# A change to a kernel

A Trainium2 kernel in Tile. Each change is traced through the code before it is run; then its result is given, and at the end why.

## The inputs

The reference program's inputs, by name, type and shape:

~~~text
x: float32 [4, 192, 128, 128]
L0_conv_w_qkv: float32 [768, 192, 1, 1]
L0_conv_w_dw: float32 [768, 1, 3, 3]
L0_conv_w_proj: float32 [192, 192, 1, 1]
L0_conv_w_fc1: float32 [12, 192, 1, 1]
L0_conv_b_fc1: float32 [12]
L0_conv_w_fc2: float32 [192, 12, 1, 1]
L0_conv_b_fc2: float32 [192]
L0_conv_temperature: float32 [8, 1, 1]
L1_conv_pos_w: float32 [192, 1, 3, 3]
L1_conv_pos_b: float32 [192]
L1_conv_qkv_w: float32 [576, 192]
L1_conv_proj_w: float32 [192, 192]
~~~

## The kernel

This version passes the check below.

~~~python
from contextlib import ExitStack
import concourse.bass as bass
import concourse.tile as tile
from concourse import mybir
from concourse._compat import with_exitstack
F32 = mybir.dt.float32
BF16 = mybir.dt.bfloat16
AF = mybir.ActivationFunctionType
ALU = mybir.AluOpType
AX = mybir.AxisListType
B, C, H, W = 4, 192, 128, 128
HEADS0 = 8
CH0 = C // HEADS0
RED = 12
NPX = H * W
HALF = 96
G = 64
NG = 3
RB = 4
NB = H // RB
PX = RB * W
RING = 12
RING_K, RING_V = 16, 20
NT = 9
HD1 = 32
NS = NG * NT * 4
GT = NT * 4
QR = 28
def segments(row, n=RB):
    out, done = [], 0
    while done < n:
        slot = (row + done) % RING
        length = min(n - done, RING - slot)
        out.append((slot, length, done))
        done += length
    return out
def dwconv_taps(nc, out, ring, w, row, start):
    slot = row % RING
    start(out, ring[:, slot : slot + RB, 1 : W + 1])
    for t in range(NT):
        if t == 4:
            continue
        dy, dx = t // 3 - 1, t % 3
        for slot, n, o in segments(row + dy):
            nc.vector.scalar_tensor_tensor(
                out[:, o : o + n, :],
                ring[:, slot : slot + n, dx : dx + W],
                w[:, t : t + 1],
                out[:, o : o + n, :],
                ALU.mult,
                ALU.add,
            )
def rows3(t):
    return t.rearrange("p (r w) -> p r w", w=W)
@with_exitstack
def channel_attention_then_dilated_attention(ctx: ExitStack, tc: tile.TileContext, d, out: bass.AP):
    nc = tc.nc
    x = d["x"]
    const = ctx.enter_context(tc.tile_pool(name="const", bufs=1))
    dram = ctx.enter_context(tc.tile_pool(name="dram", bufs=1, space=bass.MemoryType.DRAM))
    def load(pool, name):
        t = pool.tile(list(d[name].shape), d[name].dtype, tag=name, name=name)
        nc.sync.dma_start(t, d[name])
        return t
    wp1 = load(const, "wp1")
    mix1, mix2, biases = [], [], []
    for b in range(B):
        mix1.append(const.tile([128, C], F32, tag=f"mix1{b}", name=f"mix1{b}"))
        mix2.append(const.tile([128, C], F32, tag=f"mix2{b}", name=f"mix2{b}"))
        nc.sync.dma_start(mix2[b][0:G], d["wp2"])
    for p in range(B // 2):
        biases.append(const.tile([128, NG], F32, tag=f"bias{p}", name=f"bias{p}"))
    qk_dram = dram.tile([B, 2 * C, H, W], F32, tag="qk_dram", name="qk_dram")
    v_dram = dram.tile([B, C, H, W], F32, tag="v_dram", name="v_dram")
    mix_dram = dram.tile([B, C, C], F32, tag="mix_dram", name="mix_dram")
    project(tc, d, x, load, qk_dram, v_dram, biases)
    channel_attention(tc, d, load, qk_dram, mix_dram, mix1, mix2)
    second_pass(tc, d, x, load, wp1, mix1, mix2, biases, v_dram, out)
def project(tc, d, x, load, qk_dram, v_dram, biases):
    nc = tc.nc
    with ExitStack() as ctx:
        wts = ctx.enter_context(tc.tile_pool(name="p1w", bufs=1))
        rings = ctx.enter_context(tc.tile_pool(name="p1r", bufs=1))
        xs_p = ctx.enter_context(tc.tile_pool(name="p1x", bufs=4))
        u_p = ctx.enter_context(tc.tile_pool(name="p1u", bufs=4))
        v_p = ctx.enter_context(tc.tile_pool(name="p1v", bufs=6))
        junk_p = ctx.enter_context(tc.tile_pool(name="p1j", bufs=2))
        st = ctx.enter_context(tc.tile_pool(name="p1s", bufs=2))
        ps_u = ctx.enter_context(tc.tile_pool(name="p1pu", bufs=6, space=bass.MemoryType.PSUM))
        ps_g = ctx.enter_context(tc.tile_pool(name="p1pg", bufs=2, space=bass.MemoryType.PSUM))
        wx, wx2, dwv = load(wts, "wx"), load(wts, "wx2"), load(wts, "dwv")
        wl, wl2, dwl = load(wts, "wl"), load(wts, "wl2"), load(wts, "dwl")
        wprojI, wprojT = load(wts, "eye"), load(wts, "wprojT")
        fc1T, bfc1, fc2T, bfc2 = (load(wts, n) for n in ("fc1T", "bfc1", "fc2T", "bfc2"))
        nc.vector.tensor_add(wprojI, wprojI, wprojT)
        ring = rings.tile([128, 3, RING, W + 2], F32, tag="ring", name="ring")
        nc.gpsimd.memset(ring, 0.0)
        for p in range(B // 2):
            im0 = 2 * p
            xsum = st.tile([128, 3, NB], F32, tag="xsum", name=f"xsum{p}")
            xcol = st.tile([128, 3, 2, H], F32, tag="xcol", name=f"xcol{p}")
            xrow = st.tile([128, 3, 3], F32, tag="xrow", name=f"xrow{p}")
            nc.gpsimd.memset(xrow, 0.0)
            if p:
                nc.gpsimd.memset(ring[:, :, RING - 1, :], 0.0)
            for i in range(NB + 1):
                if i < NB:
                    rows = slice(i * RB, (i + 1) * RB)
                    xt = xs_p.tile([128, 3, PX], F32, tag="xt", name=f"xt{p}_{i}")
                    nc.sync.dma_start(
                        xt[:, 0:2, :], x[im0 : im0 + 2, 0:128, rows, :].rearrange("b c h w -> c b (h w)")
                    )
                    for im in range(2):
                        nc.sync.dma_start(
                            xt[im * G : (im + 1) * G, 2, :], x[im0 + im, 128:C, rows, :].rearrange("c h w -> c (h w)")
                        )
                    slot = i * RB % RING
                    us = [u_p.tile([128, 3, PX], F32, tag="us", name=f"us{p}_{i}_{im}") for im in range(2)]
                    for mt in range(3):
                        cols = slice(mt * 128, (mt + 1) * 128)
                        pus = [ps_u.tile([128, PX], F32, tag="pu", name=f"pu{p}_{i}_{mt}_{im}") for im in range(2)]
                        for im in range(2):
                            nc.tensor.matmul(pus[im], wx[:, cols], xt[:, im, :], start=True, stop=False)
                        for im in range(2):
                            half = slice(im * G, (im + 1) * G)
                            nc.tensor.matmul(pus[im], wx2[half, cols], xt[half, 2, :], start=False, stop=True)
                        for im in range(2):
                            nc.scalar.copy(us[im][:, mt, :], pus[im])
                    for im in range(2):
                        nc.sync.dma_start(
                            qk_dram[im0 + im, :, rows, :].rearrange("(m c) h w -> c m (h w)", c=128), us[im]
                        )
                    pus = [ps_u.tile([128, PX], F32, tag="pu", name=f"pv{p}_{i}_{im}") for im in range(3)]
                    for im in range(2):
                        nc.tensor.matmul(pus[im], wx[:, 2 * C : 2 * C + 128], xt[:, im, :], start=True, stop=False)
                    for im in range(2):
                        half = slice(im * G, (im + 1) * G)
                        nc.tensor.matmul(
                            pus[im], wx2[half, 2 * C : 2 * C + 128], xt[half, 2, :], start=False, stop=True
                        )
                    for im in range(2):
                        half = slice(im * G, (im + 1) * G)
                        nc.tensor.matmul(pus[2][half], wx[:, 2 * C + 128 :], xt[:, im, :], start=True, stop=False)
                    for im in range(2):
                        half = slice(im * G, (im + 1) * G)
                        nc.tensor.matmul(
                            pus[2][half], wx2[half, 2 * C + 128 :], xt[half, 2, :], start=False, stop=True
                        )
                    for k in range(3):
                        nc.scalar.copy(ring[:, k, slot : slot + RB, 1 : W + 1], rows3(pus[k]))
                    for k in range(3):
                        junk = junk_p.tile([128, PX], F32, tag="junk", name=f"jx{p}_{i}_{k}")
                        nc.scalar.activation(junk, xt[:, k, :], AF.Copy, accum_out=xsum[:, k, i : i + 1])
                        nc.gpsimd.tensor_copy(
                            xcol[:, k, :, rows].rearrange("p c r -> p r c"), rows3(xt[:, k, :])[:, :, 0 : W : W - 1]
                        )
                    if i == 0:
                        nc.vector.tensor_reduce(xrow[:, :, 2:3], xt[:, :, 0:W], AX.X, ALU.add)
                    if i == NB - 1:
                        nc.vector.tensor_reduce(xrow[:, :, 0:1], xt[:, :, PX - W : PX], AX.X, ALU.add)
                if i == 0:
                    continue
                j = i - 1
                if i == NB:
                    nc.gpsimd.memset(ring[:, :, H % RING, :], 0.0)
                vts = v_p.tile([128, 3, PX], F32, tag="vts", bufs=3, name=f"v{p}_{j}")
                for k in range(3):
                    dwconv_taps(
                        nc,
                        rows3(vts[:, k, :]),
                        ring[:, k],
                        dwv[:, k, :],
                        j * RB,
                        lambda o, a, k=k: nc.scalar.activation(o, a, AF.Copy, scale=dwv[:, k, 4:5]),
                    )
                rows = slice(j * RB, (j + 1) * RB)
                nc.sync.dma_start(
                    v_dram[im0 : im0 + 2, 0:128, rows, :].rearrange("b c h w -> c b (h w)"), vts[:, 0:2, :]
                )
                for im in range(2):
                    nc.sync.dma_start(
                        v_dram[im0 + im, 128:C, rows, :].rearrange("c h w -> c (h w)"), vts[im * G : (im + 1) * G, 2, :]
                    )
            gate_bias(nc, st, ps_g, p, xsum, xcol, xrow, wl, wl2, dwl, fc1T, bfc1, fc2T, bfc2, wprojI, biases[p])
def gate_bias(nc, st, ps_g, p, xsum, xcol, xrow, wl, wl2, dwl, fc1T, bfc1, fc2T, bfc2, wprojI, bias):
    small = lambda shape, name: st.tile(shape, F32, tag=name, name=f"{name}{p}")
    tot = small([128, 3], "tot")
    nc.vector.reduce_sum(tot, xsum, axis=AX.X)
    col = small([128, 3, 2], "col")
    nc.vector.reduce_sum(col, xcol, axis=AX.X)
    reach = small([128, 3, 3, 3], "reach")
    cut = small([128, 3, 3, 2], "cut")
    nc.vector.tensor_sub(reach[:, :, :, 1], tot.unsqueeze(2).to_broadcast([128, 3, 3]), xrow)
    for e, c in enumerate((1, 0)):
        nc.vector.tensor_copy(cut[:, :, :, e], col[:, :, c : c + 1].to_broadcast([128, 3, 3]))
        nc.vector.tensor_sub(cut[:, :, 0, e], cut[:, :, 0, e], xcol[:, :, c, H - 1])
        nc.vector.tensor_sub(cut[:, :, 2, e], cut[:, :, 2, e], xcol[:, :, c, 0])
        nc.vector.tensor_sub(reach[:, :, :, 2 * e], reach[:, :, :, 1], cut[:, :, :, e])
    taps = lambda a: a.rearrange("p y x -> p (y x)")
    lt = small([HALF, 2, 2, NT], "lt")
    for im in range(2):
        half = slice(im * G, (im + 1) * G)
        pl = ps_g.tile([HALF, 2, NT], F32, tag="pg", name=f"pl{p}_{im}")
        for m in range(2):
            cols = slice(m * HALF, (m + 1) * HALF)
            nc.tensor.matmul(pl[:, m, :], wl[:, cols], taps(reach[:, im]), start=True, stop=False)
            nc.tensor.matmul(pl[:, m, :], wl2[half, cols], taps(reach[half, 2]), start=False, stop=True)
        nc.vector.tensor_mul(lt[:, :, im, :], pl, dwl)
    pool = small([HALF, 2, 2], "pool")
    nc.vector.reduce_sum(pool, lt, axis=AX.X)
    nc.vector.tensor_scalar_mul(pool, pool, 1.0 / NPX)
    pf = ps_g.tile([RED, 2], F32, tag="pg", name=f"pf{p}")
    for s in range(2):
        nc.tensor.matmul(pf, fc1T[:, s, :], pool[:, s, :], start=s == 0, stop=s == 1)
    hid = small([RED, 2], "hid")
    nc.vector.tensor_scalar(hid, pf, bfc1, 0.0, ALU.add, ALU.max)
    pf2 = ps_g.tile([HALF, 2, 2], F32, tag="pg", name=f"pf2{p}")
    for m in range(2):
        nc.tensor.matmul(pf2[:, m, :], fc2T[:, m * HALF : (m + 1) * HALF], hid, start=True, stop=True)
    gate, sig = small([HALF, 2, 2], "gate"), small([HALF, 2, 2], "sig")
    nc.vector.tensor_add(gate, pf2, bfc2.unsqueeze(2).to_broadcast([HALF, 2, 2]))
    nc.scalar.activation(sig, gate, AF.Sigmoid)
    nc.vector.tensor_mul(gate, gate, sig)
    pb = ps_g.tile([128, NG], F32, tag="pg", name=f"pb{p}")
    for im in range(2):
        half = slice(im * G, (im + 1) * G)
        for to, cols in ((pb[:, im : im + 1], slice(0, 128)), (pb[half, 2:3], slice(128, C))):
            for s in range(2):
                nc.tensor.matmul(to, wprojI[:, s, cols], gate[:, s, im : im + 1], start=s == 0, stop=s == 1)
    nc.vector.tensor_copy(bias, pb)
def channel_attention(tc, d, load, qk_dram, mix_dram, mix1, mix2):
    nc = tc.nc
    with ExitStack() as ctx:
        wts = ctx.enter_context(tc.tile_pool(name="paw", bufs=1))
        band_p = ctx.enter_context(tc.tile_pool(name="pab", bufs=4))
        u_p = ctx.enter_context(tc.tile_pool(name="pau", bufs=3))
        q_p = ctx.enter_context(tc.tile_pool(name="paq", bufs=1))
        k_p = ctx.enter_context(tc.tile_pool(name="pak", bufs=1))
        st = ctx.enter_context(tc.tile_pool(name="pas", bufs=2))
        fin = ctx.enter_context(tc.tile_pool(name="paf", bufs=1))
        ps_c = ctx.enter_context(tc.tile_pool(name="papc", bufs=4, space=bass.MemoryType.PSUM))
        ps_g = ctx.enter_context(tc.tile_pool(name="papg", bufs=2, space=bass.MemoryType.PSUM))
        ps_s = ctx.enter_context(tc.tile_pool(name="paps", bufs=2, space=bass.MemoryType.PSUM))
        same, fold, ones = load(wts, "same"), load(wts, "fold"), load(wts, "ones")
        wph, tempr = load(wts, "wph"), load(wts, "temp")
        logits = fin.tile([CH0, B, HEADS0, CH0], F32, tag="logits", name="logits")
        nq = fin.tile([CH0, B, HEADS0], F32, tag="nq", name="nq")
        nk = fin.tile([CH0, B, HEADS0, CH0], F32, tag="nk", name="nk")
        def convolved(hd, which, pool):
            c0 = which * C + hd * CH0
            full = pool.tile([128, B, W, CH0], F32, tag="conv", name=f"conv{which}_{hd}")
            stats = st.tile([128, B, CH0, 6], F32, tag=f"stats{which}", name=f"stats{which}_{hd}")
            for c4 in range(0, CH0, 4):
                band = band_p.tile([128, 4, 3, 128], F32, tag="band", name=f"band{which}_{hd}_{c4}")
                nc.sync.dma_start(band, d["bands"][:, c0 + c4 : c0 + c4 + 4])
                u = u_p.tile([128, 4, B, W], F32, tag="u", name=f"u{which}_{hd}_{c4}")
                for b in range(B):
                    nc.sync.dma_start(
                        u[:, :, b, :], qk_dram[b, c0 + c4 : c0 + c4 + 4].rearrange("c h w -> h c w")
                    )
                for c in range(4):
                    pc = ps_c.tile([128, B, W], F32, tag="pc", name=f"pc{which}_{hd}_{c4}_{c}")
                    nc.tensor.matmul(pc, band[:, c, 1, :], u[:, c], start=True, stop=False)
                    nc.tensor.matmul(
                        pc[:, :, 1:W], band[:, c, 0, :], u[:, c, :, 0 : W - 1], start=False, stop=False
                    )
                    nc.tensor.matmul(
                        pc[:, :, 0 : W - 1], band[:, c, 2, :], u[:, c, :, 1:W], start=False, stop=True
                    )
                    nc.scalar.copy(full[:, :, :, c4 + c], pc)
                    for b in range(B):
                        nc.vector.bn_stats(stats[:, b, c4 + c, :], pc[:, b, :])
            flat = stats.rearrange("p b c s -> p (b c) s")
            sq = st.tile([128, B, CH0], F32, tag=f"sq{which}", name=f"sq{which}_{hd}")
            sqf = sq.rearrange("p b c -> p (b c)")
            nc.vector.tensor_mul(flat[:, :, 1:5:3], flat[:, :, 1:5:3], flat[:, :, 1:5:3])
            nc.vector.tensor_add(sqf, flat[:, :, 1], flat[:, :, 4])
            nc.vector.tensor_scalar_mul(sqf, sqf, float(W // 2))
            nc.vector.tensor_add(sqf, sqf, flat[:, :, 2])
            nc.vector.tensor_add(sqf, sqf, flat[:, :, 5])
            return full, sq
        def products(hd, q, sq, k, sk):
            gram = ps_g.tile([HALF, B, HALF], F32, tag="gram", name=f"gram{hd}")
            for b in range(B):
                for w in range(0, W, 4):
                    four = lambda a: a[:, b, w : w + 4, :].rearrange("p w c -> p (w c)")
                    nc.tensor.matmul(gram[:, b, :], four(q), four(k), start=w == 0, stop=w + 4 == W)
            kept = st.tile([HALF, B, CH0, 4], F32, tag="kept", name=f"kept{hd}")
            nc.vector.tensor_mul(
                kept,
                gram.rearrange("p b (w c) -> p b c w", w=4),
                same.unsqueeze(1).unsqueeze(1).to_broadcast([HALF, B, CH0, 4]),
            )
            part = st.tile([HALF, B * CH0], F32, tag="part", name=f"part{hd}")
            nc.vector.reduce_sum(part, kept.rearrange("p b c w -> p (b c) w"), axis=AX.X)
            sm = ps_s.tile([CH0, 2 * B * CH0 + B], F32, tag="sm", name=f"sm{hd}")
            nc.tensor.matmul(sm[:, : B * CH0], fold, part, start=True, stop=True)
            nc.tensor.matmul(
                sm[:, B * CH0 : 2 * B * CH0], ones[:, :CH0], sk.rearrange("p b c -> p (b c)"), start=True, stop=True
            )
            for b in range(B):
                nc.tensor.matmul(
                    sm[:, 2 * B * CH0 + b : 2 * B * CH0 + b + 1], sq[:, b, :], ones[:, :1], start=True, stop=True
                )
            by_image = lambda a: a.rearrange("p (b c) -> p b c", b=B)
            nc.vector.tensor_copy(logits[:, :, hd, :], by_image(sm[:, : B * CH0]))
            nc.vector.tensor_copy(nk[:, :, hd, :], by_image(sm[:, B * CH0 : 2 * B * CH0]))
            nc.vector.tensor_copy(nq[:, :, hd], sm[:, 2 * B * CH0 :])
        for hd in range(HEADS0):
            q, sq = convolved(hd, 0, q_p)
            k, sk = convolved(hd, 1, k_p)
            products(hd, q, sq, k, sk)
        for n in (nq, nk):
            flat = n.rearrange("p b h -> p (b h)") if n is nq else n.rearrange("p b h c -> p (b h c)")
            nc.scalar.activation(flat, flat, AF.Sqrt)
            nc.vector.tensor_scalar_max(flat, flat, 1e-12)
            nc.vector.reciprocal(flat, flat)
        nc.vector.tensor_mul(nq, nq, tempr.unsqueeze(1).to_broadcast([CH0, B, HEADS0]))
        nh = B * HEADS0
        rows = logits.rearrange("p b h c -> p (b h) c")
        wide = lambda a: a.unsqueeze(2).to_broadcast([CH0, nh, CH0])
        nc.vector.tensor_mul(rows, rows, nk.rearrange("p b h c -> p (b h) c"))
        nc.vector.tensor_mul(rows, rows, wide(nq.rearrange("p b h -> p (b h)")))
        top, tot = fin.tile([CH0, nh], F32, tag="top", name="top"), fin.tile([CH0, nh], F32, tag="tot", name="tot")
        nc.vector.tensor_reduce(top, rows, AX.X, ALU.max)
        nc.vector.tensor_sub(rows, rows, wide(top))
        nc.scalar.activation(rows, rows, AF.Exp)
        nc.vector.reduce_sum(tot, rows, axis=AX.X)
        nc.vector.reciprocal(tot, tot)
        nc.vector.tensor_mul(rows, rows, wide(tot))
        for b in range(B):
            mixed = fin.tile([CH0, HEADS0, C], F32, tag="mixed", bufs=2, name=f"mixed{b}")
            for hd in range(0, HEADS0, 2):
                pm = ps_c.tile([128, B, W], F32, tag="pc", name=f"pm{b}_{hd}")
                two = pm.rearrange("p b w -> p (b w)")[:CH0, : 2 * C].rearrange("p (h o) -> p h o", h=2)
                for e in range(2):
                    nc.tensor.matmul(two[:, e, :], logits[:, b, hd + e, :], wph[:, hd + e, :], start=True, stop=True)
                nc.vector.tensor_copy(mixed[:, hd : hd + 2, :], two)
            nc.sync.dma_start(mix_dram[b].rearrange("(h c) o -> c h o", c=CH0), mixed)
            nc.sync.dma_start(mix1[b], mix_dram[b, 0:128, :])
            nc.sync.dma_start(mix2[b][G:128], mix_dram[b, 128:C, :])
def second_pass(tc, d, x, load, wp1, mix1, mix2, biases, v_dram, out):
    nc = tc.nc
    with ExitStack() as ctx:
        pool = lambda name, bufs, **kw: ctx.enter_context(tc.tile_pool(name=name, bufs=bufs, **kw))
        wts, rings = pool("p2w", 1), pool("p2r", 1)
        in_p, y_p, w7, w5, w4, w2, w1 = (
            pool(f"p2{c}", n) for c, n in (("x", 2), ("y", 4), ("c", 7), ("a", 5), ("b", 4), ("d", 2), ("e", 1))
        )
        psum = lambda name, bufs: pool(name, bufs, space=bass.MemoryType.PSUM)
        ps_c, ps_e, ps_q, ps_y, ps_s, ps_t = (
            psum(f"p2p{c}", n) for c, n in (("c", 2), ("e", 2), ("q", 1), ("y", 1), ("s", 1), ("t", 1))
        )
        wq1, wq2, wo, posw, posb = (load(wts, n) for n in ("wq1", "wq2", "wo", "posw", "posb"))
        pick, order, spread, ident16 = (load(wts, n) for n in ("pick", "order", "spread", "ident16"))
        nc.vector.tensor_scalar_add(posw[:, :, 4], posw[:, :, 4], 1.0)
        hring = rings.tile([128, 3, RING, W + 2], F32, tag="hring", name="hring")
        kring = rings.tile([128, NG, RING_K, W + 6], F32, tag="kring", name="kring")
        vring = rings.tile([128, NG, RING_V, W + 6], F32, tag="vring", name="vring")
        nc.gpsimd.memset(hring, 0.0)
        mm = nc.tensor.matmul
        work, tiles = [], {}
        halves2 = [slice(0, G), slice(G, 128)]
        def at(t, f, *args):
            work.append((t, len(work), f, args))
        def runs(n, dy, size, reflect):
            p, i = divmod(n, NB)
            out = []
            for o in range(RB):
                r = i * RB + o + dy
                if not 0 <= r < H:
                    if not reflect:
                        continue
                    r = -r if r < 0 else 2 * (H - 1) - r
                slot = (p * H + r) % size
                if out and out[-1][0] + out[-1][1] == slot and out[-1][2] + out[-1][1] == o:
                    out[-1][1] += 1
                else:
                    out.append([slot, 1, o])
            return out
        def loads(n):
            p, i = divmod(n, NB)
            rows = slice(i * RB, (i + 1) * RB)
            t = tiles["in", n] = in_p.tile([128, 6, PX], F32, tag="in", name=f"in{n}")
            for e, of in enumerate((x, v_dram)):
                of = of[2 * p : 2 * p + 2, :, rows, :]
                nc.sync.dma_start(t[:, 2 * e : 2 * e + 2, :], of[:, 0:128].rearrange("b c h w -> c b (h w)"))
                nc.sync.dma_start(t[halves2[e], 4:6, :], of[:, 128:C].rearrange("b c h w -> c b (h w)"))
        def plan_h(n):
            p, i = divmod(n, NB)
            slot = n * RB % RING
            def product(m, j):
                if j == 0:
                    tiles["ph", n, m] = ps_c.tile([128, PX], F32, tag="pc", name=f"ph{n}_{m}")
                ps, t = tiles["ph", n, m], tiles["in", n]
                for im in range(2):
                    if m < 2 and m != im:
                        continue
                    w = (wp1, mix1[2 * p + im], mix2[2 * p + im])[j]
                    to, cols = (ps, slice(0, 128)) if m < 2 else (ps[halves2[im]], slice(128, C))
                    mm(to, w[:, cols], t[:, 2 * j + im, :], start=j == 0, stop=j == 2)
                if j == 2:
                    nc.scalar.activation(
                        hring[:, m, slot : slot + RB, 1 : W + 1],
                        rows3(tiles.pop(("ph", n, m))),
                        AF.Identity,
                        bias=biases[p][:, m : m + 1],
                    )
            for m in range(3):
                for j in range(3):
                    at(n + 0.6 + 0.4 * (3 * m + j) / 9, product, m, j)
        def plan_conv(n):
            slot = n * RB % RING
            def centre(k):
                if k == 0:
                    tiles["y", n] = y_p.tile([128, 3, PX], F32, tag="y", name=f"y{n}")
                acc = tiles["pa", n, k] = ps_y.tile([128, PX], F32, tag="pa", name=f"pa{n}_{k}")
                nc.scalar.activation(
                    rows3(acc),
                    hring[:, k, slot : slot + RB, 1 : W + 1],
                    AF.Identity,
                    bias=posb[:, k : k + 1],
                    scale=posw[:, k, 4:5],
                )
            def tap(k, t, last):
                acc = rows3(tiles["pa", n, k])
                to = rows3(tiles["y", n][:, k, :]) if last else acc
                for slot, length, o in runs(n, t // 3 - 1, RING, False):
                    nc.vector.scalar_tensor_tensor(
                        to[:, o : o + length, :],
                        hring[:, k, slot : slot + length, t % 3 : t % 3 + W],
                        posw[:, k, t : t + 1],
                        acc[:, o : o + length, :],
                        ALU.mult,
                        ALU.add,
                    )
            for k in range(3):
                at(n + 2 + (8 * k + 0.2) / 24, centre, k)
                for j, t in enumerate((0, 1, 2, 6, 7, 8, 3, 5)):
                    at(n + 2 + (8 * k + j + 0.9) / 24, tap, k, t, j == 7)
        def project(to, n, col, j):
            y = tiles["y", n]
            for im in range(2):
                half = halves2[im]
                if j == 0:
                    mm(to[half], wq1[:, col : col + G], y[:, im, :], start=True, stop=False)
                else:
                    mm(to[half], wq2[half, col : col + G], y[half, 2, :], start=False, stop=True)
        def plan_kv(n):
            def product(which, g, j):
                if j == 0:
                    tiles["pkv", n, which, g] = ps_c.tile([128, PX], F32, tag="pc", name=f"pkv{n}_{which}_{g}")
                ps = tiles["pkv", n, which, g]
                project(ps, n, which * C + g * G, j)
                if j == 0:
                    return
                del tiles["pkv", n, which, g]
                ring, size = (kring, RING_K) if which == 1 else (vring, RING_V)
                slot, pad = n * RB % size, g + 1
                rows = ring[:, g, slot : slot + RB, :]
                nc.scalar.copy(rows[:, :, 3 : 3 + W], rows3(ps))
                nc.gpsimd.tensor_copy(rows[:, :, 3 - pad : 3], rows[:, :, 3 + pad : 3 : -1])
                nc.gpsimd.tensor_copy(rows[:, :, 3 + W : 3 + W + pad], rows[:, :, W + 1 : W + 1 - pad : -1])
            for which in (1, 2):
                for g in range(NG):
                    for j in range(2):
                        at(n + 3 + 0.42 * (6 * (which - 1) + 2 * g + j) / 12, product, which, g, j)
        def windows(ring, size, n, g, t):
            dil = g + 1
            dy, dx = (t // 3 - 1) * dil, (t % 3 - 1) * dil
            for slot, length, o in runs(n, dy, size, True):
                yield ring[:, g, slot : slot + length, 3 + dx : 3 + dx + W], slice(o * W, (o + length) * W)
        def plan_scores(n):
            t0 = n + 4.65
            def query(g):
                q = tiles["q", n, g] = ps_q.tile([128, PX], F32, tag="q", name=f"q{n}_{g}")
                for j in range(2):
                    project(q, n, g * G, j)
            def prod(g, t):
                q = tiles["q", n, g]
                to = tiles["prod", n, g, t] = w7.tile([128, PX], F32, tag="prod", name=f"prod{n}_{g}_{t}")
                for win, px in windows(kring, RING_K, n, g, t):
                    nc.vector.tensor_mul(rows3(to[:, px]), rows3(q[:, px]), win)
            def pick_sums(row):
                if row == 0:
                    tiles["sc", n] = ps_s.tile([128, PX], F32, tag="sc", name=f"sc{n}")
                for k in range(4 * row, min(4 * row + 4, NG * NT)):
                    quad = k % 4
                    mm(
                        tiles["sc", n][quad * 32 : (quad + 1) * 32, :],
                        pick[:, QR - 4 * row : QR - 4 * row + 32],
                        tiles.pop(("prod", n, *divmod(k, NT))),
                        start=row == 0,
                        stop=k + 4 >= NG * NT,
                    )
            for g in range(NG):
                at(t0 + (NT * g + 0.1) / 27, query, g)
                for t in range(NT):
                    at(t0 + (NT * g + t + 0.5) / 27, prod, g, t)
            for row in range(7):
                at(t0 + min(4 * row + 4.8, 28.0) / 27, pick_sums, row)
        def plan_softmax(n):
            t0 = n + 5.65
            nh = RB * NG
            by_tap = lambda a: a.rearrange("p r (g t f) -> p (r g) t f", t=NT, f=4)
            over = lambda a: a.rearrange("p r (g t f) -> p (r g) f t", t=NT, f=4)
            wide = lambda a: a.unsqueeze(2).to_broadcast([128, nh, NT, 4])
            whole = lambda a: a.rearrange("p r (g c) -> p (r g) c", c=GT)
            part = lambda s: tiles["parts", n][:, :, :, s, :].rearrange("p r g c -> p (r g) c")
            def reorder():
                s_sb = w1.tile([128, PX], F32, tag="s_sb", name=f"s{n}")
                nc.scalar.copy(s_sb, tiles.pop(("sc", n)))
                st = tiles["st", n] = ps_t.tile([128, RB, NS], F32, tag="st", name=f"st{n}")
                for r in range(RB):
                    mm(st[:, r, :], s_sb[:, r * W : (r + 1) * W], order, start=True, stop=True)
            def top():
                mx = tiles["mx", n] = w2.tile([128, nh, 4], F32, tag="mx", name=f"mx{n}")
                nc.vector.tensor_reduce(mx, over(tiles["st", n]), AX.X, ALU.max)
            def below():
                e = tiles["e", n] = w2.tile([128, RB, NS], F32, tag="e", name=f"e{n}")
                nc.vector.tensor_sub(by_tap(e), by_tap(tiles.pop(("st", n))), wide(tiles.pop(("mx", n))))
                nc.scalar.activation(e, e, AF.Exp, scale=HD1**-0.5)
            def total():
                sm = tiles["sm", n] = w2.tile([128, nh, 4], F32, tag="sm", name=f"sm{n}")
                nc.vector.reduce_sum(sm, over(tiles["e", n]), axis=AX.X)
                nc.vector.reciprocal(sm, sm)
            def divide():
                e = tiles["e", n]
                nc.gpsimd.tensor_mul(by_tap(e), by_tap(e), wide(tiles.pop(("sm", n))))
            def part0():
                tiles["parts", n] = w2.tile([128, RB, NG, 3, GT], BF16, tag="parts", name=f"parts{n}")
                nc.scalar.copy(part(0), whole(tiles["e", n]))
            def rest():
                e = whole(tiles["e", n])
                nc.gpsimd.tensor_sub(e, e, part(0))
            def part1():
                nc.scalar.copy(part(1), whole(tiles["e", n]))
            def part2():
                nc.gpsimd.tensor_sub(part(2), whole(tiles.pop(("e", n))), part(1))
            def transposed(g):
                parts = tiles["parts", n]
                pe = ps_t.tile([128, RB, NS], F32, tag="st", name=f"pe{n}_{g}").bitcast(BF16)
                pe = pe.rearrange("p r c -> p (r c)")[:NS, :PX]
                for r in range(RB):
                    nc.tensor.transpose(
                        pe[:, r * W : (r + 1) * W], parts[:, r, g].rearrange("p s c -> p (s c)"), ident16
                    )
                e_sb = tiles["e_sb", n, g] = w2.tile([NS, PX], BF16, tag=f"e_sb{g}", name=f"e_sb{n}_{g}")
                nc.scalar.copy(e_sb, pe)
            for t, f in (
                (0.045, reorder),
                (0.07, top),
                (0.09, below),
                (0.14, total),
                (0.16, divide),
                (0.19, part0),
                (0.21, rest),
                (0.24, part1),
                (0.26, part2),
            ):
                at(t0 + t, f)
            for g in range(NG):
                at(t0 + 0.31 + 0.04 * g, transposed, g)
        def plan_mixed(n):
            p, i = divmod(n, NB)
            t0 = n + 6.1
            def expand(g, t):
                ex = tiles["ex", n, g, t] = ps_e.tile([128, PX], F32, tag="ex", name=f"ex{n}_{g}_{t}")
                mm(ex, spread[:, t, :], tiles["e_sb", n, g], start=True, stop=True)
            def term(g, t):
                ex = tiles.pop(("ex", n, g, t))
                if t == 0:
                    to = tiles["acc", n, g] = w5.tile([128, PX], F32, tag="acc", name=f"acc{n}_{g}")
                else:
                    to = w4.tile([128, PX], F32, tag="term", name=f"term{n}_{g}_{t}")
                for win, px in windows(vring, RING_V, n, g, t):
                    nc.vector.tensor_mul(rows3(to[:, px]), rows3(ex[:, px]), win)
                if t:
                    acc = tiles["acc", n, g]
                    nc.gpsimd.tensor_add(acc, acc, to)
            def outputs(m, g):
                if m == 0 and g == 0:
                    tiles["o", n] = w2.tile([128, 3, PX], F32, tag="o", name=f"o{n}")
                if g == 0:
                    tiles["po", n, m] = [
                        ps_c.tile([128, PX], F32, tag="pc", name=f"po{n}_{m}_{e}") for e in range(2 - m)
                    ]
                ps, acc, o = tiles["po", n, m], tiles["acc", n, g], tiles["o", n]
                for im in range(2):
                    half = halves2[im]
                    to, cols = (ps[0][half], slice(128, C)) if m else (ps[im], slice(0, 128))
                    mm(to, wo[half, g, cols], acc[half], start=g == 0, stop=g == NG - 1)
                if g < NG - 1:
                    return
                rows = slice(i * RB, (i + 1) * RB)
                for e in range(2 - m):
                    nc.scalar.copy(o[:, 2 * m + e, :], ps[e])
                if m == 0:
                    nc.sync.dma_start(
                        out[2 * p : 2 * p + 2, 0:128, rows, :].rearrange("b c h w -> c b (h w)"), o[:, 0:2, :]
                    )
                    return
                for im in range(2):
                    nc.sync.dma_start(
                        out[2 * p + im, 128:C, rows, :].rearrange("c h w -> c (h w)"), o[halves2[im], 2, :]
                    )
            for g in range(NG):
                for t in range(NT):
                    at(t0 + (NT * g + t - 0.6) / 27, expand, g, t)
                    at(t0 + (NT * g + t + 0.7) / 27, term, g, t)
            for m in range(2):
                for g in range(NG):
                    at(n + 7.42 + 0.03 * (3 * m + g), outputs, m, g)
        for n in range(2 * NB):
            at(n - 0.5, loads, n)
            for plan in (plan_h, plan_conv, plan_kv, plan_scores, plan_softmax, plan_mixed):
                plan(n)
        with tc.manual_schedule():
            for _, _, f, args in sorted(work, key=lambda w: w[:2]):
                f(*args)
def _shapes_only():
    import numpy as np
    f = np.float32
    eye = np.eye(C, dtype=f).reshape(2, HALF, C).transpose(1, 0, 2)
    pick = np.zeros((128, QR + 32), f)
    pick[np.arange(128), QR + np.arange(128) // HD1] = 1
    order = np.zeros((128, NS), f)
    for col in range(NS):
        order[col // 4 % 4 * 32 + col // 16 * 4 + col % 4, col] = 1
    spread = np.zeros((3, NT, 4, NT, 4, HD1), f)
    for t in range(NT):
        for h in range(4):
            spread[:, t, h, t, h] = 1
    import ml_dtypes
    bf = ml_dtypes.bfloat16
    return {
        "same": np.repeat(np.eye(4, dtype=f), CH0, axis=0),
        "fold": np.tile(np.eye(CH0, dtype=f), (4, 1)),
        "ones": np.ones((128, CH0), f),
        "eye": eye,
        "pick": pick,
        "order": order,
        "spread": spread.reshape(NS, NT, 128).astype(bf),
        "ident16": np.eye(128, dtype=f).astype(bf),
    }
def _laid_out(inputs):
    import numpy as np
    a = {k: np.asarray(v) for k, v in inputs.items()}
    wq = a["L0_conv_w_qkv"][:, :, 0, 0]
    dw = a["L0_conv_w_dw"][:, 0].reshape(4 * C, NT)
    wproj = a["L0_conv_w_proj"][:, :, 0, 0]
    w1 = a["L1_conv_qkv_w"]
    def halves(w):
        return w.reshape(2, HALF, -1).transpose(1, 0, 2)
    def twice(w):
        g = w.reshape(NG, G, -1).transpose(1, 0, 2)
        return np.concatenate([g, g])
    def rest(w):
        return np.concatenate([w[128:], w[128:]])
    def by_tile(w):
        return np.stack([w[:128], w[:128], rest(w)], axis=1)
    bands = np.zeros((H, 2 * C, 3, H), dw.dtype)
    taps = dw[: 2 * C].reshape(2 * C, 3, 3)
    for dy in range(3):
        o = np.arange(max(0, 1 - dy), min(H, H + 1 - dy))
        bands[o + dy - 1, :, :, o] = taps[:, dy, :]
    wx = wq[: 3 * C].T
    out = {
        "x": a["x"],
        "wx": wx[:128],
        "wx2": rest(wx),
        "bands": bands,
        "wl": wq[3 * C :].T[:128],
        "wl2": rest(wq[3 * C :].T),
        "dwl": halves(dw[3 * C :]),
        "wprojT": halves(wproj.T),
        "fc1T": halves(a["L0_conv_w_fc1"][:, :, 0, 0].T),
        "bfc1": a["L0_conv_b_fc1"].reshape(RED, 1),
        "fc2T": a["L0_conv_w_fc2"][:, :, 0, 0].T,
        "bfc2": a["L0_conv_b_fc2"].reshape(2, HALF).T,
        "temp": np.broadcast_to(a["L0_conv_temperature"].reshape(1, HEADS0), (CH0, HEADS0)),
        "wph": wproj.T.reshape(HEADS0, CH0, C).transpose(1, 0, 2),
        "dwv": by_tile(dw[2 * C : 3 * C]),
        "wp1": wproj.T[:128],
        "wp2": wproj.T[128:],
        "posw": by_tile(a["L1_conv_pos_w"].reshape(C, NT)),
        "posb": by_tile(a["L1_conv_pos_b"].reshape(C, 1))[:, :, 0],
        "wq1": w1.T[:128],
        "wq2": rest(w1.T),
        "wo": twice(a["L1_conv_proj_w"].T),
        **_shapes_only(),
    }
    return {k: np.ascontiguousarray(v) for k, v in out.items()}
def build(arrays):
    import concourse.bacc as bacc
    nc = bacc.Bacc("TRN2", target_bir_lowering=False, num_devices=1)
    d = {
        n: nc.dram_tensor(f"in_{n}", a.shape, mybir.dt.from_np(a.dtype), kind="ExternalInput").ap()
        for n, a in arrays.items()
    }
    out = nc.dram_tensor("out_0", (B, C, H, W), F32, kind="ExternalOutput").ap()
    with tile.TileContext(nc) as tc:
        channel_attention_then_dilated_attention(tc, d, out)
    return nc
def kernel(**inputs):
    from concourse.bass_utils import run_bass_kernel_spmd
    arrays = _laid_out(inputs)
    nc = build(arrays)
    r = run_bass_kernel_spmd(nc, [{f"in_{n}": v for n, v in arrays.items()}], core_ids=[0])
    return r.results[0]["out_0"]
~~~

## The check

Each version is built for the chip and then run in the instruction-level simulator with its race detector on. The run must end, and the outputs must be finite and agree with the reference within bounds. A version can fail by a data race, a semaphore race, a deadlock, NaN or inf, wrong values, a read of memory that it has not written, or a refusal by the build. The simulator fills memory that was never written with NaN and refuses most reads of bytes that still belong to an earlier tile. Tile gives a tile its slot at its first write; tiles of one tag take their slots in the order in which the code first writes them, while other ready work may be reordered; a deadlock over slots is found when the kernel is built. The race detector takes semaphore waits and drains, with what follows from them, as order. Queue order serves between TensorE's matmuls and transposes, except in the row-tile case below; on another engine it does not order a compute instruction's write after an earlier compute instruction's read, whatever the distance. It also counts as data races, when nothing orders them, two engines on one PSUM bank and 32-partition quadrant, reads included; two matmuls from different row tiles of one tiling mode into one bank and quadrant; and two Pool instructions in which different Q7 cores both read or both write the same 16 partitions, the cores being counted from each operand's start partition. A wait on an engine's compute instruction covers its earlier compute instructions. Most reads of SBUF or PSUM bytes last written under another tensor's name are refused, padding included.

## Change 1, to the kernel above

~~~diff
--- before.py
+++ after.py
@@ -70,7 +70,7 @@
         nc.sync.dma_start(mix2[b][0:G], d["wp2"])
     for p in range(B // 2):
         biases.append(const.tile([128, NG], F32, tag=f"bias{p}", name=f"bias{p}"))
-    qk_dram = dram.tile([B, 2 * C, H, W], F32, tag="qk_dram", name="qk_dram")
+    qk_dram = dram.tile([2 * C, H, B, W], F32, tag="qk_dram", name="qk_dram")
     v_dram = dram.tile([B, C, H, W], F32, tag="v_dram", name="v_dram")
     mix_dram = dram.tile([B, C, C], F32, tag="mix_dram", name="mix_dram")
     project(tc, d, x, load, qk_dram, v_dram, biases)
@@ -82,7 +82,7 @@
         wts = ctx.enter_context(tc.tile_pool(name="p1w", bufs=1))
         rings = ctx.enter_context(tc.tile_pool(name="p1r", bufs=1))
         xs_p = ctx.enter_context(tc.tile_pool(name="p1x", bufs=4))
-        u_p = ctx.enter_context(tc.tile_pool(name="p1u", bufs=4))
+        u_p = ctx.enter_context(tc.tile_pool(name="p1u", bufs=2))
         v_p = ctx.enter_context(tc.tile_pool(name="p1v", bufs=6))
         junk_p = ctx.enter_context(tc.tile_pool(name="p1j", bufs=2))
         st = ctx.enter_context(tc.tile_pool(name="p1s", bufs=2))
@@ -115,7 +115,7 @@
                             xt[im * G : (im + 1) * G, 2, :], x[im0 + im, 128:C, rows, :].rearrange("c h w -> c (h w)")
                         )
                     slot = i * RB % RING
-                    us = [u_p.tile([128, 3, PX], F32, tag="us", name=f"us{p}_{i}_{im}") for im in range(2)]
+                    us = u_p.tile([128, 3, RB, 2, W], F32, tag="us", name=f"us{p}_{i}")
                     for mt in range(3):
                         cols = slice(mt * 128, (mt + 1) * 128)
                         pus = [ps_u.tile([128, PX], F32, tag="pu", name=f"pu{p}_{i}_{mt}_{im}") for im in range(2)]
@@ -125,10 +125,10 @@
                             half = slice(im * G, (im + 1) * G)
                             nc.tensor.matmul(pus[im], wx2[half, cols], xt[half, 2, :], start=False, stop=True)
                         for im in range(2):
-                            nc.scalar.copy(us[im][:, mt, :], pus[im])
-                    for im in range(2):
+                            nc.scalar.copy(us[:, mt, :, im, :], rows3(pus[im]))
                         nc.sync.dma_start(
-                            qk_dram[im0 + im, :, rows, :].rearrange("(m c) h w -> c m (h w)", c=128), us[im]
+                            qk_dram[cols, rows, im0 : im0 + 2, :].rearrange("c h b w -> c h (b w)"),
+                            us[:, mt].rearrange("p h b w -> p h (b w)"),
                         )
                     pus = [ps_u.tile([128, PX], F32, tag="pu", name=f"pv{p}_{i}_{im}") for im in range(3)]
                     for im in range(2):
@@ -232,8 +232,8 @@
     nc = tc.nc
     with ExitStack() as ctx:
         wts = ctx.enter_context(tc.tile_pool(name="paw", bufs=1))
-        band_p = ctx.enter_context(tc.tile_pool(name="pab", bufs=4))
-        u_p = ctx.enter_context(tc.tile_pool(name="pau", bufs=3))
+        band_p = ctx.enter_context(tc.tile_pool(name="pab", bufs=3))
+        u_p = ctx.enter_context(tc.tile_pool(name="pau", bufs=1))
         q_p = ctx.enter_context(tc.tile_pool(name="paq", bufs=1))
         k_p = ctx.enter_context(tc.tile_pool(name="pak", bufs=1))
         st = ctx.enter_context(tc.tile_pool(name="pas", bufs=2))
@@ -246,30 +246,51 @@
         logits = fin.tile([CH0, B, HEADS0, CH0], F32, tag="logits", name="logits")
         nq = fin.tile([CH0, B, HEADS0], F32, tag="nq", name="nq")
         nk = fin.tile([CH0, B, HEADS0, CH0], F32, tag="nk", name="nk")
+        us = [u_p.tile([128, 2, 3, 2, B * W], F32, tag=f"u{e}", name=f"u{e}") for e in range(2)]
+        for u, engine in zip(us, (nc.vector, nc.gpsimd)):
+            engine.memset(u, 0.0)
         def convolved(hd, which, pool):
             c0 = which * C + hd * CH0
             full = pool.tile([128, B, W, CH0], F32, tag="conv", name=f"conv{which}_{hd}")
             stats = st.tile([128, B, CH0, 6], F32, tag=f"stats{which}", name=f"stats{which}_{hd}")
-            for c4 in range(0, CH0, 4):
-                band = band_p.tile([128, 4, 3, 128], F32, tag="band", name=f"band{which}_{hd}_{c4}")
-                nc.sync.dma_start(band, d["bands"][:, c0 + c4 : c0 + c4 + 4])
-                u = u_p.tile([128, 4, B, W], F32, tag="u", name=f"u{which}_{hd}_{c4}")
-                for b in range(B):
-                    nc.sync.dma_start(
-                        u[:, :, b, :], qk_dram[b, c0 + c4 : c0 + c4 + 4].rearrange("c h w -> h c w")
-                    )
-                for c in range(4):
-                    pc = ps_c.tile([128, B, W], F32, tag="pc", name=f"pc{which}_{hd}_{c4}_{c}")
-                    nc.tensor.matmul(pc, band[:, c, 1, :], u[:, c], start=True, stop=False)
-                    nc.tensor.matmul(
-                        pc[:, :, 1:W], band[:, c, 0, :], u[:, c, :, 0 : W - 1], start=False, stop=False
-                    )
-                    nc.tensor.matmul(
-                        pc[:, :, 0 : W - 1], band[:, c, 2, :], u[:, c, :, 1:W], start=False, stop=True
-                    )
-                    nc.scalar.copy(full[:, :, :, c4 + c], pc)
-                    for b in range(B):
-                        nc.vector.bn_stats(stats[:, b, c4 + c, :], pc[:, b, :])
+            for e0 in range(0, CH0 // 2, 3):
+                band = band_p.tile([128, 2, 3, 3, 3, 32], F32, tag="band", name=f"band{which}_{hd}_{e0}")
+                u = us[e0 // 3 % 2]
+                for e in range(2):
+                    first = c0 + e * (CH0 // 2) + e0
+                    for r in range(2):
+                        nc.sync.dma_start(
+                            band[r * G : r * G + 34, e].rearrange("p c v x o -> p c (v x o)"),
+                            d["bands"][:, first : first + 3, :],
+                        )
+                    for j in range(4):
+                        top, end = max(0, 32 * j - 1), min(H, 32 * j + 33)
+                        at = (j + e) % 2 * G + top - (32 * j - 1)
+                        nc.sync.dma_start(
+                            u[at : at + end - top, e, :, j // 2, :],
+                            qk_dram[first : first + 3, top:end].rearrange("c h b w -> h c (b w)"),
+                        )
+                for c in range(3):
+                    pcs = [
+                        ps_c.tile([128, B, W], F32, tag="pc", name=f"pc{which}_{hd}_{e0}_{c}_{e}") for e in range(2)
+                    ]
+                    for dx in (1, 0, 2):
+                        to, of = slice(max(0, 1 - dx), min(W, W + 1 - dx)), slice(max(0, dx - 1), min(W, W + dx - 1))
+                        for j in range(4):
+                            for e in range(2):
+                                half = slice((j + e) % 2 * G, (j + e) % 2 * G + 34)
+                                nc.tensor.matmul(
+                                    pcs[e][32 * j : 32 * j + 32, :, to],
+                                    band[half, e, c, (0, 1, 1, 2)[j], dx, :],
+                                    u[half, e, c, j // 2, :].rearrange("p (b w) -> p b w", w=W)[:, :, of],
+                                    start=dx == 1,
+                                    stop=dx == 2,
+                                )
+                    for e in range(2):
+                        ch = e * (CH0 // 2) + e0 + c
+                        nc.scalar.copy(full[:, :, :, ch], pcs[e])
+                        for b in range(B):
+                            nc.vector.bn_stats(stats[:, b, ch, :], pcs[e][:, b, :])
             flat = stats.rearrange("p b c s -> p (b c) s")
             sq = st.tile([128, B, CH0], F32, tag=f"sq{which}", name=f"sq{which}_{hd}")
             sqf = sq.rearrange("p b c -> p (b c)")
@@ -329,7 +350,7 @@
         nc.vector.reciprocal(tot, tot)
         nc.vector.tensor_mul(rows, rows, wide(tot))
         for b in range(B):
-            mixed = fin.tile([CH0, HEADS0, C], F32, tag="mixed", bufs=2, name=f"mixed{b}")
+            mixed = fin.tile([CH0, HEADS0, C], F32, tag="mixed", name=f"mixed{b}")
             for hd in range(0, HEADS0, 2):
                 pm = ps_c.tile([128, B, W], F32, tag="pc", name=f"pm{b}_{hd}")
                 two = pm.rearrange("p b w -> p (b w)")[:CH0, : 2 * C].rearrange("p (h o) -> p h o", h=2)
@@ -659,11 +680,14 @@
         return np.concatenate([w[128:], w[128:]])
     def by_tile(w):
         return np.stack([w[:128], w[:128], rest(w)], axis=1)
-    bands = np.zeros((H, 2 * C, 3, H), dw.dtype)
+    bands = np.zeros((34, 2 * C, 3, 3, 32), dw.dtype)
     taps = dw[: 2 * C].reshape(2 * C, 3, 3)
+    o = np.arange(32)
     for dy in range(3):
-        o = np.arange(max(0, 1 - dy), min(H, H + 1 - dy))
-        bands[o + dy - 1, :, :, o] = taps[:, dy, :]
+        bands[o + dy, :, :, :, o] = taps[:, None, dy, :]
+    bands[0, :, 0] = 0
+    bands[33, :, 2] = 0
+    bands = bands.reshape(34, 2 * C, 288)
     wx = wq[: 3 * C].T
     out = {
         "x": a["x"],
~~~

### Trace

1. The hunks in order.
- `qk_dram` becomes [2C, H, B, W].
- Pass-one pool `p1u` goes from 4 buffers to 2; `us` is one tile [128, 3, RB, 2, W].
- The copies write `us[:, mt, :, im, :]`, and one store per `mt` replaces one per image.
- In `channel_attention`, `pab` goes 4 to 3 and `pau` 3 to 1. Two persistent tiles `u0`, `u1` are memset on Vector and Pool.
- `convolved` splits the 128-row band product into four 32-row strips on 34 input rows, at partitions 0 or 64, two channels at once in two `pc` banks.
- `mixed` loses its second buffer.
- The host `bands` becomes [34, 2C, 288].

2. The pass-one store. For mt=2, `cols` is 256:384, inside 2C=384. `qk_dram[cols, rows, im0 : im0 + 2, :]` is [128, 4, 2, 128], and (b w) merges because the strides are 128 and 1. The source `us[:, mt]` has the same order h, b, w. The copy takes `rows3(pus[im])`, [128, 4, 128], into [128, 4, 128]. Is every byte written before its store? Both `im` copies precede the store in each `mt` trip. The tile is 3\*4\*2\*128\*4 = 12288 B, two buffers, the same 24576 B as before.

3. The host table. In `bands[o + dy, :, :, :, o] = taps[:, None, dy, :]` the two index arrays are separated by slices, so the target is (32, 2C, 3, 3); the value (2C, 1, 3) broadcasts over the variant v and leaves dx last. Row p holds input row 32j-1+p, and output o needs input 32j+o+dy-1, which is p = o+dy. That agrees. `bands[0, :, 0] = 0` kills row -1 for v=0, and `bands[33, :, 2] = 0` kills row 128 for v=2; `(0, 1, 1, 2)[j]` picks them for j=0 and j=3.

4. The loads of `u`.
- e=0, j=0: top 0, end 33, at = 0+0+1 = 1, partitions 1..33, slot 0.
- j=1: top 31, end 65, at 64, partitions 64..97, slot 0.
- j=2: top 63, end 97, at 0, slot 1.
- j=3: top 95, end 128, at 64, partitions 64..96, slot 1.
- For e=1 the halves swap.

The four regions of one e are disjoint. Unwritten inside the reads are row 0 of j=0 and row 33 of j=3. Could they be NaN, since 0 times NaN is NaN? `engine.memset(u, 0.0)` covers the whole tile under the same name, and no later load touches those rows at that slot, because j fixes half and slot. They stay zero through all heads.

5. The band. `band[r * G : r * G + 34, e]` is loaded at 0..33 and 64..97, with p, c, (v x o) matching [34, 3, 288]. The matmul reads exactly `half` = 34 partitions, so nothing outside the loaded rows is touched.

6. Channels and columns. e0 is 0, 3, 6, 9; `ch = e * 12 + e0 + c` covers 0..23 once, and `first` is c0 + e\*12 + e0, so data and destination agree. dx=1: to and of are 0:128. dx=0: to 1:128, of 0:127. dx=2: to 0:127, of 1:128. These equal the removed products. `us[e0 // 3 % 2]` alternates 0, 1, 0, 1; each reload overwrites bytes that earlier matmuls read, and Tile tracks that write-after-read on the tile.

7. Written bits. For one (j, e), dx=1 comes first with start over all 512 columns of quadrant j. On trn2 the Trainium skill's PSUM page says such a start clears bits in that bank for the quadrants written only, so the start at j=1 does not disturb j=0. M=32 fills a quadrant exactly. dx=0 and dx=2 then add on bits that are set.

8. Do two row tiles meet in one bank and quadrant? The row half is (j+e)%2, fixed for a given bank and quadrant. pcs[0] gets quadrant 0 from rows 0, quadrant 1 from rows 64, quadrant 2 from rows 0, quadrant 3 from rows 64; pcs[1] gets the reverse. Neighbours in issue order, (j, e=0) and (j, e=1), use different banks; then (j, e=1) and (j+1, e=0) have the same row tile. Different row tiles share a bank only in different quadrants, and the check names bank and quadrant together. Across slot reuse, `pc` has 4 buffers and two tiles per trip, and a new tile waits for the Scalar and Vector readers, which waited for the matmuls. The `pm` tiles come by the same route. That suspicion is closed by `half = slice((j + e) % 2 * G, (j + e) % 2 * G + 34)`.

9. Evacuation. Scalar copies `pcs[e]` and Vector runs `bn_stats` on the same bank; two engines on one bank would collide, but Tile serialises same-bank pairs within a tensor. The next matmuls use the other two slots.

10. Operand legality. K=34 starts at 0 or 64 and ends at 97. The output starts at 0, 32, 64 or 96 with 32 partitions. By the skill's tensor page, tile positions follow those start partitions in 32 steps, and these match. A 64-row by 32-column tile is new in this kernel; `pick` already uses 32 columns and `wx2[half]` 64 rows, and nothing printed forbids the pair. N is 512 or 508, within a bank.

11. Slots. `pcs[0]` is first written before `pcs[1]`, in the order of the tile calls. `mixed` with one buffer waits for its DMA before the next b; that DMA depends only on the copies before it, so no cycle forms. The three `band` slots are freed by matmuls that need only `u` and `pc`. No deadlock appears.

12. SBUF in bytes during `channel_attention`.
- band 3\*6912 = 20736; u 2\*24576 = 49152; q and k 98304.
- stats 9216; sq 1536; kept 3072; part 768.
- logits 3072; nq 128; nk 3072; top and tot 256; mixed 6144.
- same (16 B, padded to 32), fold, ones 224; wph 6144; temp 32.
- const: 768 + 8\*768 + two biases padded to 32, so 6976.

The sum is 208832. 224 KiB less 16 KiB is about 208 KiB, so about 4,000 B remain. All sizes but the biases and same are multiples of 32, so padding to 32 B adds nothing more. A small builder constant would still fit. Pass two needs about 205.7 KB and is unchanged.

13. Pool memset of `u1` starts at partition 0 over all 128 partitions, as other Pool instructions nearby do, so cores keep their own partitions. Names `top`, `at` and `end` are local to `convolved`.

14. Weighing. No fault is found. The riskiest access is the pair of row tiles writing one `pc` bank, closed by the fixed half per (j, e); next is the about 4,000 B of SBUF left, and then the 64 by 32 tile shape. The forecast is a pass.

Verdict before the run: it passes the check (chance of passing: 82 in 100).

### Result

The version passed the check. It also gave the right result on a Trainium2 chip.

## Why change 1 passed

A near version read memory that it had not written, or went out of bounds:

~~~text
RuntimeError: Attempt to read data for sbuf tensor u0_0_6_6439 (id: 453) accessed memory that's potentially conflicting with
  - u0_0_0_6193 (line 255, id: 449)
~~~

From that version to this one:

~~~diff
--- before.py
+++ after.py
@@ -234,5 +234,5 @@
         wts = ctx.enter_context(tc.tile_pool(name="paw", bufs=1))
         band_p = ctx.enter_context(tc.tile_pool(name="pab", bufs=3))
-        u_p = ctx.enter_context(tc.tile_pool(name="pau", bufs=2))
+        u_p = ctx.enter_context(tc.tile_pool(name="pau", bufs=1))
         q_p = ctx.enter_context(tc.tile_pool(name="paq", bufs=1))
         k_p = ctx.enter_context(tc.tile_pool(name="pak", bufs=1))
@@ -247,4 +247,7 @@
         nq = fin.tile([CH0, B, HEADS0], F32, tag="nq", name="nq")
         nk = fin.tile([CH0, B, HEADS0, CH0], F32, tag="nk", name="nk")
+        us = [u_p.tile([128, 2, 3, 2, B * W], F32, tag=f"u{e}", name=f"u{e}") for e in range(2)]
+        for u, engine in zip(us, (nc.vector, nc.gpsimd)):
+            engine.memset(u, 0.0)
         def convolved(hd, which, pool):
             c0 = which * C + hd * CH0
@@ -253,7 +256,5 @@
             for e0 in range(0, CH0 // 2, 3):
                 band = band_p.tile([128, 2, 3, 3, 3, 32], F32, tag="band", name=f"band{which}_{hd}_{e0}")
-                u = u_p.tile([128, 2, 3, 2, B * W], F32, tag="u", name=f"u{which}_{hd}_{e0}")
-                if not (which or hd or e0 > 3):
-                    nc.gpsimd.memset(u, 0.0)
+                u = us[e0 // 3 % 2]
                 for e in range(2):
                     first = c0 + e * (CH0 // 2) + e0
~~~

The strips read 34 partitions, but the edge strips load only 33. For j=0 the load covers partitions 1 to 33 of its half in slot 0, leaving the first row. For j=3 it covers 33 rows of its half in slot 1, leaving the last. The matmul still takes `u[half, e, c, j // 2, :]` whole. The zero weights `bands[0, :, 0] = 0` and `bands[33, :, 2] = 0` make those rows harmless only if they hold finite data that belongs to the tile being read.

The near version took a fresh `u` tile per trip from two buffers and zeroed it only under `if not (which or hd or e0 > 3)`, that is, for the first two trips. The third tile, `u0_0_6`, reused the slot of `u0_0_0` without a memset. Its edge rows were last written under the old name, and the message names exactly that pair. The rule, from the check and the message, is that most reads of SBUF or PSUM bytes last written under another tensor's name are refused, this matmul's included.

Here `us = [u_p.tile(...) ... for e in range(2)]` makes two tiles that live through all heads, `engine.memset(u, 0.0)` writes each whole, and `u = us[e0 // 3 % 2]` only alternates between them. Since j and e alone fix half and slot, no load touches the edge rows again.

The trace in hindsight. The forecast was right. Step 4 decided it: it found the unwritten rows 0 and 33 and closed them by the whole-tile memset "under the same name", which is what the near version lacked. Recounting its load ranges gives the same partitions. Step 12's listed terms do sum to 208832, leaving about 4,000 B; the build's acceptance settles that doubt about space. Step 10 left the 64-row by 32-column tile resting on "nothing printed forbids the pair"; the simulator pass and the right result on a chip settle this use. Step 8's row-tile argument recounts correctly: half depends on (j + e) % 2, so one bank and quadrant always sees one row tile within a trip.

To carry over. When tiles are only partly reloaded on each trip but read whole, check that the unwritten rows were zeroed under the same tile name; a memset limited to the first trips does not carry to a new tile in the same slot.
